# A change to a kernel

A Trainium2 kernel in raw Bass. Each change is traced through the code before it is run; then its result is given, and at the end why.

## The kernel

This version passes the check below.

~~~python
from contextlib import ExitStack
import concourse.bass as bass
import numpy as np
from concourse import mybir
F32 = mybir.dt.float32
BF16 = mybir.dt.bfloat16
I32 = mybir.dt.int32
ALU = mybir.AluOpType
ACT = mybir.ActivationFunctionType
P = 128
SQ = 32
FG = 4
HOT = 5
LOADED = 4
SPLIT = 112
SPLIT_AFTER = [("c", 0), ("c", 2), ("c", 4), ("c", 5)]
PARTS = 3
RING = 2
UNITS = 8
ROWS = 7
QUARTERS = 4
MAX_PIECE = 2048
HIDDEN = 512
def hots(t, n_tiles):
    return HOT - 1 if t == n_tiles - 1 else HOT
def schedule(t, n_tiles):
    if t == 0:
        order = "c0 c1 c2 c3 c4 l0 c5 l1 c6 l2 c7 l3 l4"
    elif t == 1:
        order = "d0 c0 d1 l0 d2 c1 d3 l1 d4 c2 d5 c3 l2 d6 c4 l3 d7 c5 c6 l4 c7"
    elif t < n_tiles - 1:
        order = ("c0 d0 f l0 c1 d1 1.0 1.1 d2 c2 l1 d3 c3 1.2 1.3 d4 c4 l2 d5 c5 2.0 2.1 d6 "
                 "c6 l3 d7 c7 l4")
    elif t == n_tiles - 1:
        order = ("c0 d0 f l0 d1 1.0 d2 l1 1.1 d3 c1 l2 1.2 d4 l3 1.3 d5 d6 2.0 c2 d7 2.1 c3 f+ d0+ 1.0+ 1.1+ "
                 "d1+ c4 1.2+ 1.3+ d2+ c5 d3+ 2.0+ 2.1+ d4+ c6 d5+ c7")
    else:
        order = "d6 d7"
    late = {"c": 0, "l": 0, "d": 1, "f": 2, "1": 2, "2": 2}
    return [(x[0], int(x[1:].strip(".+") or 0), t - late[x[0]] + x.count("+")) for x in order.split()]
def units(t, n_tiles, n_fields):
    h = hots(t, n_tiles)
    n = n_fields - h
    many = UNITS // QUARTERS if t == n_tiles - 1 else UNITS
    n //= UNITS // many
    sizes = [n // many + (k < n % many) for k in range(many)] * (UNITS // many)
    return [range(h + sum(sizes[:k]), h + sum(sizes[:k + 1])) for k in range(UNITS)]
def slot_order(table_rows):
    by_size = sorted(range(len(table_rows)), key=lambda f: (table_rows[f], f))
    hot = sorted(by_size[:HOT])
    return hot + [f for f in range(len(table_rows)) if f not in hot]
def pick_order(fields, n_dense):
    n = len(fields)
    half = n // 2
    def row(slot_a, slot_b):
        a, b = sorted((fields[slot_a], fields[slot_b]))
        return a * (n - 1) - a * (a - 1) // 2 + b - a - 1
    order = []
    for j in range(n - 1):
        for k in range(1, half + 1):
            order.append(row(j, j + k) if j + k < n else row(j + k - n, j + 1))
    order += [n * (n - 1) // 2 + d for d in range(n_dense)]
    rows = np.array(order).reshape(-1, P).T
    columns = np.arange(HIDDEN).reshape(P, -1).T.reshape(-1)
    return rows[:, :, None], columns[None, None, :]
def in_quarters(x):
    by_quarter = x.reshape(QUARTERS, P // QUARTERS, -1, QUARTERS)
    return by_quarter.transpose(3, 1, 0, 2).reshape(P, -1)
def lay_out_ids(ids, fields):
    of_tile = ids[:, fields].reshape(-1, P, len(fields))
    gathered = of_tile.copy()
    h = hots(len(of_tile) - 1, len(of_tile))
    gathered[-1, :, h:] = in_quarters(of_tile[-1, :, h:])
    gathered = gathered.transpose(1, 0, 2).reshape(-1, P)
    looked_up = of_tile[:, :, :HOT].transpose(0, 2, 1).reshape(-1, P)
    return np.ascontiguousarray(np.concatenate([gathered, looked_up]), dtype=np.int32)
def first_rows(_, table_rows, fields):
    begin = np.tile(np.concatenate([[0], np.cumsum(table_rows)])[fields], (P, 1))
    last = begin.copy()
    last[:, HOT - 1:] = in_quarters(begin[:, HOT - 1:])
    return np.concatenate([begin, last]).astype(np.int32)
def dlrm_tower(nc, dense, ids, starts, table, table_rows, fields, w1, b1, w2, b2, w3, out):
    N = starts.shape[1]
    B = dense.shape[0]
    TILES = B // P
    D = table.shape[1]
    ND = dense.shape[1]
    H1, H2 = w1.shape[2], w2.shape[1]
    DC = D // P
    Q = P // SQ
    HALF = N // 2
    F1 = N * HALF
    FC = F1 // P
    C1 = H1 // P
    V = table_rows[fields[0]]
    VC = -(-V // P)
    VP = V // VC
    VH = VC // 2
    DG = SQ // 8
    assert N == SQ and DC == 2 and ND == HALF and H1 == HIDDEN and VP * VC == V and VC % 2 == 0
    assert all(table_rows[f] == V for f in fields[:HOT])
    uses = [(t, kind, k) for period in range(TILES) for kind, k, t in schedule(period, TILES) if kind in "cl"]
    use_no = {use: n for n, use in enumerate(uses)}
    units_of = [units(t, TILES, N) for t in range(TILES)]
    cold = [(t, k) for t in range(TILES) for k in range(UNITS)]
    cold_no = {unit: n for n, unit in enumerate(cold)}
    assert all(max(map(len, of_tile)) <= FG and of_tile[-1][-1] == N - 1 for of_tile in units_of)
    assert sorted(uses) == sorted([(t, "c", k) for t, k in cold]
                                  + [(t, "l", k) for t in range(TILES) for k in range(hots(t, TILES))])
    one_hots = [(0, h) for h in range(hots(0, TILES))]
    one_hots += [(t + 1, k) for t, kind, k in uses if kind == "l" and t + 1 < TILES and k < hots(t + 1, TILES)]
    def first_use(t):
        return min(use_no[use] for use in uses if use[0] == t)
    def uses_until(t, quarter):
        many = UNITS if t < TILES - 1 else UNITS // QUARTERS * (quarter + 1)
        return 1 + max(use_no[use] for use in uses if use[0] == t and (use[1] == "l" or use[2] < many))
    def landed_count(n):
        return 16 * sum(len(units_of[t][k]) for t, k in cold[n % ROWS:n + 1:ROWS])
    with ExitStack() as ctx:
        def sb(name, shape, dt=F32):
            return ctx.enter_context(nc.sbuf_tensor(name, shape, dt))
        def psum(name, shape):
            return ctx.enter_context(nc.psum_tensor(name, shape, F32))
        def sem(name):
            return ctx.enter_context(nc.semaphore(name))
        ids_all = sb("ids_all", [P, TILES, N], I32)
        starts_sb = sb("starts_sb", [P, 2, N], I32)
        rows = [sb(f"rows{r}", [P, FG, D]) for r in range(ROWS)]
        turned = [sb(f"turned{u}", [P, DC, P, N]) for u in range(2)]
        squares = sb("squares", [P, N * N])
        picked = sb("picked", [P, F1])
        dense_sb = sb("dense_sb", [P, TILES, ND])
        feats = sb("feats", [P, FC, P])
        hid1 = sb("hid1", [P, C1, P])
        hid2 = sb("hid2", [P, H2])
        y_all = sb("y_all", [P, TILES])
        y_rows = sb("y_rows", [TILES, P])
        w1_sb = sb("w1_sb", [P, FC, H1])
        w2_sb = sb("w2_sb", [P, C1, H2])
        b1_sb = sb("b1_sb", [P, C1])
        b2_sb = sb("b2_sb", [P, H2])
        w3_sb = sb("w3_sb", [P, H2])
        ident = sb("ident", [P, P])
        flat = turned[1][0:VP].rearrange("p c s f -> p (c s f)")
        loaded = [flat[:, u * VC * D:(u + 1) * VC * D].rearrange("p (v d) -> p v d", d=D) for u in range(LOADED)]
        parts = sb("parts", [VP, PARTS, HOT, VC, D], BF16)
        hot_ids = [sb(f"hot_ids{u}", [P, HOT, P], I32) for u in range(2)]
        one_hot = sb("one_hot", [VP, VC, HOT, P], BF16)
        row_int = sb("row_int", [VP, VC], I32)
        row_no = sb("row_no", [VP, VC])
        ring_ps = [psum(f"ring_ps{k}", [P, DC, FG, P]) for k in range(RING)]
        dots_ps = psum("dots_ps", [P, SQ, N])
        feat_ps = psum("feat_ps", [P, FC, P])
        hid1_ps = feat_ps
        hid2_ps = psum("hid2_ps", [P, H2])
        y_ps = ring_ps[1][0:TILES, 0, 1, :]
        last_feat_ps = [ring_ps[0][:, b, :, :] for b in range(2)]
        last_hid1_ps = [ring_ps[1][:, b, 0, :] for b in range(2)]
        last_hid1_ps += [dots_ps[:, b * HALF:b * HALF + FG, :].rearrange("p g f -> p (g f)") for b in range(2)]
        ids_landed = [sem("first_ids_landed"), sem("ids_landed")]
        rows_known = sem("rows_known")
        weights_landed = sem("weights_landed")
        ends_landed = sem("ends_landed")
        dense_landed = sem("dense_landed")
        ident_zero = sem("ident_zero")
        ident_ready = sem("ident_ready")
        row_ints_made = sem("row_ints_made")
        row_nos_made = sem("row_nos_made")
        table_landed = [sem(f"table_landed{u}") for u in range(LOADED)]
        parts_made_act = sem("parts_made_act")
        parts_made_dve = sem("parts_made_dve")
        hot_ids_landed = [sem(f"hot_ids_landed{u}") for u in range(2)]
        one_hot_made = sem("one_hot_made")
        rows_landed = [sem(f"rows_landed{r}") for r in range(ROWS)]
        ring_ready = sem("ring_ready")
        ring_moved = [sem("ring_moved_dve"), sem("ring_moved_act")]
        dots_ready = sem("dots_ready")
        squared = sem("squared")
        pairs_picked = [sem("pairs_picked_act"), sem("pairs_picked_dve")]
        dense_put = sem("dense_put")
        feat_ready = sem("feat_ready")
        feat_moved = sem("feat_moved")
        last_feat_moved = sem("last_feat_moved")
        hid1_ready = sem("hid1_ready")
        hid1_moved = sem("hid1_moved")
        hid2_ready = sem("hid2_ready")
        hid2_biased = sem("hid2_biased")
        y_made = sem("y_made")
        y_turned = sem("y_turned")
        y_moved = sem("y_moved")
        y_stored = sem("y_stored")
        def made_by(t, h):
            return one_hots.index((t, h)) + 1
        def halves(x):
            return [x[:, u * VH:(u + 1) * VH, :] for u in range(2)]
        def part(k, j):
            return halves(parts[:, k, j, :, :])
        def pick(copy, half):
            j, end = ((0, HALF - 1), (HALF - 1, N - 1))[half]
            flat = squares[:]
            pairs = bass.AP(flat.tensor, flat.offset + (N + 1) * j + 1, [list(flat.ap[0]), [N + 1, end - j], [1, HALF]])
            return copy(picked[:, j * HALF:end * HALF].rearrange("p (j k) -> p j k", k=HALF), pairs)
        block = ctx.enter_context(nc.Block())
        n_rows = P * TILES * N // P
        ids_cold = ids[0:n_rows, :].rearrange("(p a) b -> p (a b)", p=P).rearrange("p (t f) -> p t f", f=N)
        ids_hot = ids[n_rows:, :].rearrange("(t h) s -> t (h s)", h=HOT)
        @block.sync
        def _(sp):
            def load_hot_ids(t):
                sp.dma_start(hot_ids[t % 2][:].rearrange("p h s -> p (h s)"),
                             ids_hot[t:t + 1, :].to_broadcast([P, HOT * P])).then_inc(hot_ids_landed[t % 2], 16)
            def load_table(j):
                if j >= LOADED:
                    sp.wait_ge(parts_made_dve, 4 * (j + 1 - LOADED))
                first = sum(table_rows[:fields[j]])
                rows_of = table[first:first + V, :].rearrange("(p c) d -> p c d", c=VC)
                for p in (slice(0, SPLIT), slice(SPLIT, VP)):
                    sp.dma_start(loaded[j % LOADED][p], rows_of[p], max_dma_last_dim=MAX_PIECE).then_inc(table_landed[j % LOADED], 16)
            sp.dma_start(ids_all[:, 0:1, :], ids_cold[:, 0:1, :]).then_inc(ids_landed[0], 16)
            sp.dma_start(starts_sb[:], starts.rearrange("(u p) f -> p u f", p=P)).then_inc(ids_landed[0], 16)
            load_table(0)
            load_hot_ids(0)
            load_table(1)
            sp.dma_start(ids_all[:, 1:, :], ids_cold[:, 1:, :]).then_inc(ids_landed[1], 16)
            load_hot_ids(1)
            for j in range(2, HOT):
                load_table(j)
            with nc.allow_non_contiguous_dma(reason="a bias column for each partition, a few hundred elements"):
                sp.dma_start(b1_sb[:], b1.rearrange("(p c) -> p c", c=C1)).then_inc(weights_landed, 16)
            sp.dma_start(dense_sb[:], dense.rearrange("(t p) d -> p t d", p=P)).then_inc(dense_landed, 16)
            sp.dma_start(w1_sb[:], w1, max_dma_last_dim=MAX_PIECE).then_inc(weights_landed, 16)
            sp.dma_start(w2_sb[:], w2.rearrange("(p c) n -> p c n", c=C1), max_dma_last_dim=MAX_PIECE).then_inc(weights_landed, 16)
            sp.dma_start(b2_sb[:], b2.rearrange("(a n) -> a n", a=1).to_broadcast([P, H2])).then_inc(ends_landed, 16)
            sp.dma_start(w3_sb[:], w3.rearrange("n a -> a n").to_broadcast([P, H2])).then_inc(ends_landed, 16)
            for t in range(TILES):
                if t + 2 < TILES:
                    sp.wait_ge(one_hot_made, max(made_by(t, h) for h in range(hots(t, TILES))))
                    load_hot_ids(t + 2)
            sp.wait_ge(y_moved, 1)
            sp.dma_start(out.rearrange("(t p) a -> t (p a)", p=P), y_rows[:]).then_inc(y_stored, 16)
            sp.wait_ge(y_stored, 16)
        @block.gpsimd
        def _(pool):
            pool.memset(ident[:], 0.0).then_inc(ident_zero, 1)
            pool.wait_ge(ident_zero, 1)
            pool.affine_select(out=ident[:], in_=ident[:], compare_op=ALU.not_equal, fill=1.0, base=0,
                               pattern=[[-1, P]], channel_multiplier=1).then_inc(ident_ready, 1)
            pool.iota(row_int[:], [[1, VC]], base=0, channel_multiplier=VC).then_inc(row_ints_made, 1)
            for n, (t, k) in enumerate(cold):
                if k == 0 and t < 2:
                    pool.wait_ge(rows_known, 1 + 2 * t)
                if n >= ROWS:
                    before = cold[n - ROWS]
                    pool.wait_ge(ring_ready, DC * (use_no[before[0], "c", before[1]] + 1))
                for a, f in enumerate(units_of[t][k]):
                    pool.indirect_dma_start(
                        rows[n % ROWS][:, a, :], None, table,
                        bass.IndirectOffsetOnAxis(ap=ids_all[:, t, f:f + 1], axis=0),
                    ).then_inc(rows_landed[n % ROWS], 16)
        @block.tensor
        def _(pe):
            def ring_free(use, c):
                if use >= RING:
                    pe.wait_ge(ring_moved[c], use + 1 - RING)
            def turn(t, k):
                use, slots, n = use_no[t, "c", k], units_of[t][k], cold_no[t, k]
                pe.wait_ge(rows_landed[n % ROWS], landed_count(n))
                for c in range(DC):
                    ring_free(use, c)
                    for a in range(len(slots)):
                        last = pe.transpose(ring_ps[use % RING][:, c, a, :], rows[n % ROWS][:, a, c * P:(c + 1) * P], ident[:])
                    last.then_inc(ring_ready, 1)
            def look_up(t, h):
                use = use_no[t, "l", h]
                pe.wait_ge(one_hot_made, made_by(t, h))
                if t < 2:
                    pe.wait_ge(parts_made_dve, 4 * h + 4)
                for c in range(DC):
                    ring_free(use, c)
                    for v in range(VC):
                        for x in range(PARTS):
                            last = pe.matmul(ring_ps[use % RING][:, c, 0, :], parts[:, x, h, v, c * P:(c + 1) * P],
                                             one_hot[:, v, h, :], start=(v == 0 and x == 0),
                                             stop=(v == VC - 1 and x == PARTS - 1))
                    last.then_inc(ring_ready, 1)
            def dots(n, k):
                quarter = k * QUARTERS * DG // SQ
                if k == 0 or n == TILES - 1 and k * DG % (SQ // QUARTERS) == 0:
                    for moved in ring_moved:
                        pe.wait_ge(moved, uses_until(n, quarter))
                if k == 0 and n:
                    pe.wait_ge(squared, 2 * n)
                for g in range(k * DG, (k + 1) * DG):
                    for c in range(DC):
                        for q in range(Q):
                            x = turned[n % 2][:, c, g * Q + q, :]
                            last = pe.matmul(dots_ps[q * SQ:(q + 1) * SQ, g, :], x, x, start=(c == 0), stop=(c == DC - 1))
                if (k + 1) * DG == SQ:
                    last.then_inc(dots_ready, 1)
            def feature(n):
                for half in pairs_picked:
                    pe.wait_ge(half, n + 1)
                pe.wait_ge(dense_put, n + 1)
                if n:
                    pe.wait_ge(hid1_moved, n * C1)
                for c in range(FC):
                    last = pe.transpose(feat_ps[:, c, :], picked[:, c * P:(c + 1) * P], ident[:])
                last.then_inc(feat_ready, 1)
            def layer1(n, m):
                if m == 0:
                    if n == 0:
                        pe.wait_ge(weights_landed, 48)
                    pe.wait_ge(feat_moved, n + 1)
                for c in range(FC):
                    last = pe.matmul(hid1_ps[:, m, :], w1_sb[:, c, m * P:(m + 1) * P], feats[:, c, :],
                                     start=(c == 0), stop=(c == FC - 1))
                if m == C1 - 1:
                    last.then_inc(hid1_ready, 1)
            def layer2(n, u):
                if u == 0:
                    pe.wait_ge(hid1_moved, (n + 1) * C1)
                    if n:
                        pe.wait_ge(y_made, n)
                for c in range(u * C1 // 2, (u + 1) * C1 // 2):
                    last = pe.matmul(hid2_ps[:], hid1[:, c, :], w2_sb[:, c, :], start=(c == 0), stop=(c == C1 - 1))
                if u:
                    last.then_inc(hid2_ready, 1)
            def last_tower(n):
                half = FC // 2
                pe.wait_ge(pairs_picked[0], n + 1)
                for c in range(FC):
                    if c == 1:
                        pe.wait_ge(pairs_picked[1], n + 1)
                        pe.wait_ge(dense_put, n + 1)
                    last = pe.transpose(last_feat_ps[c // half][:, c % half, :], picked[:, c * P:(c + 1) * P], ident[:])
                    if c % half == half - 1:
                        last.then_inc(feat_ready, 1)
                for h in range(2):
                    pe.wait_ge((feat_moved, last_feat_moved)[h], (n + 1, 1)[h])
                    for m in range(C1):
                        for c in range(h * half, (h + 1) * half):
                            last = pe.matmul(last_hid1_ps[m], w1_sb[:, c, m * P:(m + 1) * P], feats[:, c, :],
                                             start=(c == 0), stop=(c == FC - 1))
                        if h:
                            last.then_inc(hid1_ready, 1)
                pe.wait_ge(y_made, n)
                for c in range(C1):
                    pe.wait_ge(hid1_moved, n * C1 + c + 1)
                    last = pe.matmul(hid2_ps[:], hid1[:, c, :], w2_sb[:, c, :], start=(c == 0), stop=(c == C1 - 1))
                last.then_inc(hid2_ready, 1)
                pe.wait_ge(y_made, TILES)
                pe.transpose(y_ps, y_all[:], ident[:]).then_inc(y_turned, 1)
            pe.wait_ge(ident_ready, 1)
            for period in range(TILES + 1):
                for kind, k, t in schedule(period, TILES):
                    if kind == "c":
                        turn(t, k)
                    elif kind == "l":
                        look_up(t, k)
                    elif kind == "d":
                        dots(t, k)
                    elif kind == "f":
                        feature(t)
                    elif kind == "1":
                        layer1(t, k)
                    else:
                        layer2(t, k)
            last_tower(TILES - 1)
        def move_turned(eng, copy, c, t, kind, k):
            use = use_no[t, kind, k]
            eng.wait_ge(ring_ready, DC * use + (1 + c))
            if use == first_use(1):
                eng.wait_ge((parts_made_act, parts_made_dve)[c], 4 * HOT)
            if t > 1 and use == first_use(t):
                eng.wait_ge(dots_ready, t - 1)
            if kind == "l":
                samples, slots, fields_in = slice(0, P), range(k, k + 1), 1
            elif t < TILES - 1:
                samples, slots, fields_in = slice(0, P), units_of[t][k], 1
            else:
                quarter = k * QUARTERS // UNITS
                samples, fields_in = slice(quarter * P // QUARTERS, (quarter + 1) * P // QUARTERS), QUARTERS
                skipped = units_of[t][k][0] - units_of[t][k - k % (UNITS // QUARTERS)][0]
                first = hots(t, TILES) + QUARTERS * skipped
                slots = range(first, first + QUARTERS * len(units_of[t][k]))
            copy(turned[t % 2][:, c, samples, slots[0]:slots[-1] + 1],
                 ring_ps[use % RING][:, c, 0:len(slots) // fields_in, :].rearrange("p a (f s) -> p s (a f)", f=fields_in)
                 ).then_inc(ring_moved[c], 1)
        @block.vector
        def _(dve):
            def make_one_hot(t, h, end):
                dve.wait_ge(hot_ids_landed[t % 2], 16 * (t // 2 + 1))
                for v in range(VC):
                    last = dve.tensor_scalar(one_hot[:, v, h:end, :], hot_ids[t % 2][0:VP, h:end, :], row_no[:, v:v + 1], None, ALU.is_equal)
                last.then_inc(one_hot_made, end - h)
            def split(j):
                halves_of = halves(loaded[j % LOADED])
                for u, x in enumerate(halves_of):
                    dve.wait_ge(parts_made_act, 4 * j + 1 + u)
                    dve.tensor_tensor(x, x, part(0, j)[u], ALU.subtract).then_inc(parts_made_dve, 1)
                for u, x in enumerate(halves_of):
                    dve.wait_ge(parts_made_act, 4 * j + 3 + u)
                    dve.tensor_tensor(part(2, j)[u], x, part(1, j)[u], ALU.subtract).then_inc(parts_made_dve, 1)
            def square(t):
                dve.wait_ge(dots_ready, t + 1)
                if t:
                    dve.wait_ge(pairs_picked[0], t)
                    dve.wait_ge(pairs_picked[1], t)
                for rows_j in (slice(0, HALF), slice(HALF, N)):
                    dve.transpose(squares[:, rows_j.start * N:rows_j.stop * N].rearrange("p (j i) -> p j i", i=N),
                                  dots_ps[:, :, rows_j].rearrange("p s j -> p j s")).then_inc(squared, 1)
                if t:
                    dve.wait_ge(feat_ready, t)
                else:
                    dve.wait_ge(dense_landed, 16)
                dve.tensor_copy(picked[:, F1 - ND:], dense_sb[:, t, :]).then_inc(dense_put, 1)
                dve.wait_ge(squared, 2 * t + 2)
                pick(dve.tensor_copy, 1).then_inc(pairs_picked[1], 1)
            def finish(n):
                dve.wait_ge(hid2_ready, n + 1)
                if n == 0:
                    dve.wait_ge(ends_landed, 32)
                dve.tensor_tensor(hid2_ps[:], hid2_ps[:], b2_sb[:], ALU.add).then_inc(hid2_biased, 1)
                dve.wait_ge(hid2_biased, n + 1)
                dve.scalar_tensor_tensor(hid2[:], hid2_ps[:], 0.0, w3_sb[:], ALU.max, ALU.mult, accum_out=y_all[:, n:n + 1]).then_inc(y_made, 1)
            def starts_of(n, u):
                return starts_sb[:, u:u + 1, :].to_broadcast([P, n, N])
            dve.wait_ge(ids_landed[0], 32)
            dve.tensor_tensor(ids_all[:, 0:1, :], ids_all[:, 0:1, :], starts_of(1, 0), ALU.add).then_inc(rows_known, 1)
            dve.wait_ge(row_ints_made, 1)
            dve.tensor_copy(row_no[:], row_int[:]).then_inc(row_nos_made, 1)
            split(0)
            for period in range(TILES + 1):
                for kind, k, t in schedule(period, TILES):
                    if kind in "cl":
                        move_turned(dve, dve.tensor_copy, 0, t, kind, k)
                    if t == 0 and (kind, k) in SPLIT_AFTER:
                        split(SPLIT_AFTER.index((kind, k)) + 1)
                    if kind == "l" and (t + 1, k) in one_hots:
                        dve.wait_ge(ring_ready, DC * use_no[t, "l", k] + DC)
                        make_one_hot(t + 1, k, k + 1)
                    if kind == "d" and (k + 1) * DG == SQ:
                        square(t)
                    if kind == "2" and k:
                        finish(t)
                    if t == 0 and kind == "c" and k == 1:
                        dve.wait_ge(ids_landed[1], 16)
                        dve.tensor_tensor(ids_all[:, 1:TILES - 1, :], ids_all[:, 1:TILES - 1, :], starts_of(TILES - 2, 0), ALU.add).then_inc(rows_known, 1)
                        dve.tensor_tensor(ids_all[:, TILES - 1:, :], ids_all[:, TILES - 1:, :], starts_of(1, 1), ALU.add).then_inc(rows_known, 1)
                        dve.wait_ge(row_nos_made, 1)
                        make_one_hot(0, 0, hots(0, TILES))
            n = TILES - 1
            dve.wait_ge(feat_ready, TILES + 1)
            dve.tensor_copy(feats[:, FC // 2:, :], last_feat_ps[1][:, 0:FC // 2, :]).then_inc(last_feat_moved, 1)
            finish(n)
            dve.wait_ge(y_turned, 1)
            dve.tensor_copy(y_rows[:].rearrange("t (g q) -> t q g", q=Q), y_ps.rearrange("t (q g) -> t q g", q=Q)).then_inc(y_moved, 1)
        @block.scalar
        def _(act):
            def split(j):
                act.wait_ge(table_landed[j % LOADED], 32 * (j // LOADED + 1))
                halves_of = halves(loaded[j % LOADED])
                for u, x in enumerate(halves_of):
                    act.copy(part(0, j)[u], x).then_inc(parts_made_act, 1)
                for u, x in enumerate(halves_of):
                    act.wait_ge(parts_made_dve, 4 * j + 1 + u)
                    act.copy(part(1, j)[u], x).then_inc(parts_made_act, 1)
            def pick_first(t):
                act.wait_ge(squared, 2 * t + 2)
                if t:
                    act.wait_ge(feat_ready, t)
                pick(act.copy, 0).then_inc(pairs_picked[0], 1)
            def move_feature(n):
                act.wait_ge(feat_ready, n + 1)
                act.copy(feats[:], feat_ps[:]).then_inc(feat_moved, 1)
            def relu1(n):
                act.wait_ge(hid1_ready, n + 1)
                for m in range(C1):
                    act.activation(hid1[:, m, :], hid1_ps[:, m, :], ACT.Relu, bias=b1_sb[:, m:m + 1]).then_inc(hid1_moved, 1)
            split(0)
            for period in range(TILES + 1):
                for kind, k, t in schedule(period, TILES):
                    if kind in "cl":
                        move_turned(act, act.copy, 1, t, kind, k)
                    if t == 0 and (kind, k) in SPLIT_AFTER:
                        split(SPLIT_AFTER.index((kind, k)) + 1)
                    if kind == "d" and (k + 1) * DG == SQ:
                        pick_first(t)
                    if kind == "f":
                        move_feature(t)
                    if kind == "1" and k == C1 - 1:
                        if t == 0:
                            act.wait_ge(weights_landed, 48)
                        relu1(t)
            n = TILES - 1
            act.wait_ge(feat_ready, TILES)
            act.copy(feats[:, 0:FC // 2, :], last_feat_ps[0][:, 0:FC // 2, :]).then_inc(feat_moved, 1)
            for m in range(C1):
                act.wait_ge(hid1_ready, TILES + m)
                act.activation(hid1[:, m, :], last_hid1_ps[m], ACT.Relu, bias=b1_sb[:, m:m + 1]).then_inc(hid1_moved, 1)
def kernel(**inputs):
    import numpy as _np
    import concourse.bacc as _bacc
    from concourse import mybir as _mybir
    from concourse.bass_utils import run_bass_kernel_spmd as _run
    nc = _bacc.Bacc("TRN2", target_bir_lowering=False, num_devices=1)
    n_tables = sum(name.startswith("tbl_") for name in inputs)
    laid = {name: _np.ascontiguousarray(a) for name, a in inputs.items()}
    tables = [laid.pop(f"tbl_{f}") for f in range(n_tables)]
    table_rows = [a.shape[0] for a in tables]
    fields = slot_order(table_rows)
    laid["table"] = _np.concatenate(tables, axis=0)
    laid["ids"] = _np.ascontiguousarray(lay_out_ids(laid["ids"], fields))
    laid["starts"] = _np.ascontiguousarray(first_rows(laid["ids"].shape[1], table_rows, fields))
    n_samples, n_dense = laid["dense_ctx"].shape
    laid["dense_ctx"] = _np.ascontiguousarray(
        laid["dense_ctx"].reshape(n_samples // P, SQ, P // SQ, n_dense).transpose(0, 2, 1, 3).reshape(n_samples, n_dense))
    laid["W_top1"] = _np.ascontiguousarray(laid["W_top1"][pick_order(fields, n_dense)])
    arrays = {f"in_{name}": a for name, a in laid.items()}
    arg = {
        name: nc.dram_tensor(f"in_{name}", a.shape, _mybir.dt.from_np(a.dtype), kind="ExternalInput").ap()
        for name, a in laid.items()
    }
    out = nc.dram_tensor("out_0", (n_samples, 1), _mybir.dt.float32, kind="ExternalOutput").ap()
    dlrm_tower(nc, arg["dense_ctx"], arg["ids"], arg["starts"], arg["table"], table_rows, fields,
               arg["W_top1"], arg["b_top1"], arg["W_top2"], arg["b_top2"], arg["W_top3"], out)
    r = _run(nc, [arrays], core_ids=[0])
    return r.results[0]["out_0"]
~~~

## The check

Each version is built for the chip and then run in the instruction-level simulator with its race detector on. The run must end, and the outputs must be finite and agree with the reference within bounds. A version can fail by a data race, a semaphore race, a deadlock, NaN or inf, wrong values, a read of memory that it has not written, or a refusal by the build. The simulator fills memory that was never written with NaN and refuses most reads of bytes that still belong to an earlier tile.

## Change 1, to the kernel above

~~~diff
--- before.py
+++ after.py
@@ -21,8 +21,16 @@
 QUARTERS = 4
 MAX_PIECE = 2048
 HIDDEN = 512
+LAST_SINGLES = 4
+SINGLE_OF = (3, 5, 7)
+AT_A_TIME = 16
+SINGLES = 4
 def hots(t, n_tiles):
-    return HOT - 1 if t == n_tiles - 1 else HOT
+    return 0 if t == n_tiles - 1 else HOT
+def singles(t, n_tiles, n_fields):
+    if t == n_tiles - 1:
+        return range(LAST_SINGLES)
+    return range(n_fields - (t in SINGLE_OF), n_fields)
 def schedule(t, n_tiles):
     if t == 0:
         order = "c0 c1 c2 c3 c4 l0 c5 l1 c6 l2 c7 l3 l4"
@@ -31,20 +39,23 @@
     elif t < n_tiles - 1:
         order = ("c0 d0 f l0 c1 d1 1.0 1.1 d2 c2 l1 d3 c3 1.2 1.3 d4 c4 l2 d5 c5 2.0 2.1 d6 "
                  "c6 l3 d7 c7 l4")
+        if t in SINGLE_OF:
+            order = order.replace("l4", "s l4")
     elif t == n_tiles - 1:
-        order = ("c0 d0 f l0 d1 1.0 d2 l1 1.1 d3 c1 l2 1.2 d4 l3 1.3 d5 d6 2.0 c2 d7 2.1 c3 f+ d0+ 1.0+ 1.1+ "
+        order = ("c0 d0 f s d1 1.0 d2 1.1 c1 d3 1.2 d4 1.3 d5 d6 2.0 c2 d7 2.1 c3 f+ d0+ 1.0+ 1.1+ "
                  "d1+ c4 1.2+ 1.3+ d2+ c5 d3+ 2.0+ 2.1+ d4+ c6 d5+ c7")
     else:
         order = "d6 d7"
-    late = {"c": 0, "l": 0, "d": 1, "f": 2, "1": 2, "2": 2}
+    late = {"c": 0, "l": 0, "s": 0, "d": 1, "f": 2, "1": 2, "2": 2}
     return [(x[0], int(x[1:].strip(".+") or 0), t - late[x[0]] + x.count("+")) for x in order.split()]
 def units(t, n_tiles, n_fields):
-    h = hots(t, n_tiles)
-    n = n_fields - h
-    many = UNITS // QUARTERS if t == n_tiles - 1 else UNITS
+    last = t == n_tiles - 1
+    begin = LAST_SINGLES if last else hots(t, n_tiles)
+    n = n_fields - hots(t, n_tiles) - len(singles(t, n_tiles, n_fields))
+    many = UNITS // QUARTERS if last else UNITS
     n //= UNITS // many
     sizes = [n // many + (k < n % many) for k in range(many)] * (UNITS // many)
-    return [range(h + sum(sizes[:k]), h + sum(sizes[:k + 1])) for k in range(UNITS)]
+    return [range(begin + sum(sizes[:k]), begin + sum(sizes[:k + 1])) for k in range(UNITS)]
 def slot_order(table_rows):
     by_size = sorted(range(len(table_rows)), key=lambda f: (table_rows[f], f))
     hot = sorted(by_size[:HOT])
@@ -63,21 +74,23 @@
     rows = np.array(order).reshape(-1, P).T
     columns = np.arange(HIDDEN).reshape(P, -1).T.reshape(-1)
     return rows[:, :, None], columns[None, None, :]
+def all_singles(n_tiles, n_fields):
+    return [(t, f) for t in range(n_tiles) for f in singles(t, n_tiles, n_fields)]
 def in_quarters(x):
     by_quarter = x.reshape(QUARTERS, P // QUARTERS, -1, QUARTERS)
     return by_quarter.transpose(3, 1, 0, 2).reshape(P, -1)
 def lay_out_ids(ids, fields):
     of_tile = ids[:, fields].reshape(-1, P, len(fields))
     gathered = of_tile.copy()
-    h = hots(len(of_tile) - 1, len(of_tile))
-    gathered[-1, :, h:] = in_quarters(of_tile[-1, :, h:])
+    gathered[-1, :, LAST_SINGLES:] = in_quarters(of_tile[-1, :, LAST_SINGLES:])
     gathered = gathered.transpose(1, 0, 2).reshape(-1, P)
     looked_up = of_tile[:, :, :HOT].transpose(0, 2, 1).reshape(-1, P)
-    return np.ascontiguousarray(np.concatenate([gathered, looked_up]), dtype=np.int32)
+    single = [of_tile[t, :, f] for t, f in all_singles(len(of_tile), len(fields))]
+    return np.ascontiguousarray(np.concatenate([gathered, looked_up, single]), dtype=np.int32)
 def first_rows(_, table_rows, fields):
     begin = np.tile(np.concatenate([[0], np.cumsum(table_rows)])[fields], (P, 1))
     last = begin.copy()
-    last[:, HOT - 1:] = in_quarters(begin[:, HOT - 1:])
+    last[:, LAST_SINGLES:] = in_quarters(begin[:, LAST_SINGLES:])
     return np.concatenate([begin, last]).astype(np.int32)
 def dlrm_tower(nc, dense, ids, starts, table, table_rows, fields, w1, b1, w2, b2, w3, out):
     N = starts.shape[1]
@@ -99,21 +112,23 @@
     DG = SQ // 8
     assert N == SQ and DC == 2 and ND == HALF and H1 == HIDDEN and VP * VC == V and VC % 2 == 0
     assert all(table_rows[f] == V for f in fields[:HOT])
-    uses = [(t, kind, k) for period in range(TILES) for kind, k, t in schedule(period, TILES) if kind in "cl"]
+    uses = [(t, kind, k) for period in range(TILES) for kind, k, t in schedule(period, TILES) if kind in "cls"]
     use_no = {use: n for n, use in enumerate(uses)}
     units_of = [units(t, TILES, N) for t in range(TILES)]
     cold = [(t, k) for t in range(TILES) for k in range(UNITS)]
+    single = all_singles(TILES, N)
     cold_no = {unit: n for n, unit in enumerate(cold)}
-    assert all(max(map(len, of_tile)) <= FG and of_tile[-1][-1] == N - 1 for of_tile in units_of)
+    assert all(max(map(len, of_tile)) <= FG for of_tile in units_of)
     assert sorted(uses) == sorted([(t, "c", k) for t, k in cold]
-                                  + [(t, "l", k) for t in range(TILES) for k in range(hots(t, TILES))])
+                                  + [(t, "l", k) for t in range(TILES) for k in range(hots(t, TILES))]
+                          + sorted({(t, "s", 0) for t, f in single}))
     one_hots = [(0, h) for h in range(hots(0, TILES))]
     one_hots += [(t + 1, k) for t, kind, k in uses if kind == "l" and t + 1 < TILES and k < hots(t + 1, TILES)]
     def first_use(t):
         return min(use_no[use] for use in uses if use[0] == t)
     def uses_until(t, quarter):
         many = UNITS if t < TILES - 1 else UNITS // QUARTERS * (quarter + 1)
-        return 1 + max(use_no[use] for use in uses if use[0] == t and (use[1] == "l" or use[2] < many))
+        return 1 + max(use_no[use] for use in uses if use[0] == t and (use[1] in "ls" or use[2] < many))
     def landed_count(n):
         return 16 * sum(len(units_of[t][k]) for t, k in cold[n % ROWS:n + 1:ROWS])
     with ExitStack() as ctx:
@@ -126,6 +141,8 @@
         ids_all = sb("ids_all", [P, TILES, N], I32)
         starts_sb = sb("starts_sb", [P, 2, N], I32)
         rows = [sb(f"rows{r}", [P, FG, D]) for r in range(ROWS)]
+        single_rows = [sb(f"single_rows{u}", [P, D]) for u in range(SINGLES)]
+        single_ids = sb("single_ids", [len(single), P], I32)
         turned = [sb(f"turned{u}", [P, DC, P, N]) for u in range(2)]
         squares = sb("squares", [P, N * N])
         picked = sb("picked", [P, F1])
@@ -172,6 +189,8 @@
         hot_ids_landed = [sem(f"hot_ids_landed{u}") for u in range(2)]
         one_hot_made = sem("one_hot_made")
         rows_landed = [sem(f"rows_landed{r}") for r in range(ROWS)]
+        single_ids_landed = sem("single_ids_landed")
+        single_landed = [sem(f"single_landed{u}") for u in range(SINGLES)]
         ring_ready = sem("ring_ready")
         ring_moved = [sem("ring_moved_dve"), sem("ring_moved_act")]
         dots_ready = sem("dots_ready")
@@ -203,12 +222,13 @@
         block = ctx.enter_context(nc.Block())
         n_rows = P * TILES * N // P
         ids_cold = ids[0:n_rows, :].rearrange("(p a) b -> p (a b)", p=P).rearrange("p (t f) -> p t f", f=N)
-        ids_hot = ids[n_rows:, :].rearrange("(t h) s -> t (h s)", h=HOT)
+        ids_hot = ids[n_rows:n_rows + TILES * HOT, :].rearrange("(t h) s -> t (h s)", h=HOT)
+        ids_single = ids[n_rows + TILES * HOT:, :]
+        def load_hot_ids(eng, t):
+            eng.dma_start(hot_ids[t % 2][:].rearrange("p h s -> p (h s)"),
+                          ids_hot[t:t + 1, :].to_broadcast([P, HOT * P])).then_inc(hot_ids_landed[t % 2], 16)
         @block.sync
         def _(sp):
-            def load_hot_ids(t):
-                sp.dma_start(hot_ids[t % 2][:].rearrange("p h s -> p (h s)"),
-                             ids_hot[t:t + 1, :].to_broadcast([P, HOT * P])).then_inc(hot_ids_landed[t % 2], 16)
             def load_table(j):
                 if j >= LOADED:
                     sp.wait_ge(parts_made_dve, 4 * (j + 1 - LOADED))
@@ -216,13 +236,27 @@
                 rows_of = table[first:first + V, :].rearrange("(p c) d -> p c d", c=VC)
                 for p in (slice(0, SPLIT), slice(SPLIT, VP)):
                     sp.dma_start(loaded[j % LOADED][p], rows_of[p], max_dma_last_dim=MAX_PIECE).then_inc(table_landed[j % LOADED], 16)
+            def fetch_single(n):
+                field = fields[single[n][1]]
+                first, count = sum(table_rows[:field]), table_rows[field]
+                of_field = table[first:first + count, :]
+                if n >= SINGLES:
+                    sp.wait_ge(ring_ready, DC * (use_no[single[n - SINGLES][0], "s", 0] + 1))
+                for p in range(0, P, AT_A_TIME):
+                    _, row_of = nc.values_load_multi_w_load_instructions(
+                        single_ids[n:n + 1, p:p + AT_A_TIME], engines=[mybir.EngineType.SP], min_val=0, max_val=count - 1,
+                        skip_runtime_bounds_check_because="an id is a row of its table")
+                    for a in range(AT_A_TIME):
+                        sp.dma_start(single_rows[n % SINGLES][p + a:p + a + 1, :], of_field[bass.ds(row_of[a], 1), :]
+                                     ).then_inc(single_landed[n % SINGLES], 16)
             sp.dma_start(ids_all[:, 0:1, :], ids_cold[:, 0:1, :]).then_inc(ids_landed[0], 16)
             sp.dma_start(starts_sb[:], starts.rearrange("(u p) f -> p u f", p=P)).then_inc(ids_landed[0], 16)
             load_table(0)
-            load_hot_ids(0)
+            load_hot_ids(sp, 0)
             load_table(1)
             sp.dma_start(ids_all[:, 1:, :], ids_cold[:, 1:, :]).then_inc(ids_landed[1], 16)
-            load_hot_ids(1)
+            sp.dma_start(single_ids[:], ids_single).then_inc(single_ids_landed, 16)
+            load_hot_ids(sp, 1)
             for j in range(2, HOT):
                 load_table(j)
             with nc.allow_non_contiguous_dma(reason="a bias column for each partition, a few hundred elements"):
@@ -232,10 +266,9 @@
             sp.dma_start(w2_sb[:], w2.rearrange("(p c) n -> p c n", c=C1), max_dma_last_dim=MAX_PIECE).then_inc(weights_landed, 16)
             sp.dma_start(b2_sb[:], b2.rearrange("(a n) -> a n", a=1).to_broadcast([P, H2])).then_inc(ends_landed, 16)
             sp.dma_start(w3_sb[:], w3.rearrange("n a -> a n").to_broadcast([P, H2])).then_inc(ends_landed, 16)
-            for t in range(TILES):
-                if t + 2 < TILES:
-                    sp.wait_ge(one_hot_made, max(made_by(t, h) for h in range(hots(t, TILES))))
-                    load_hot_ids(t + 2)
+            sp.wait_ge(single_ids_landed, 16)
+            for n in range(len(single)):
+                fetch_single(n)
             sp.wait_ge(y_moved, 1)
             sp.dma_start(out.rearrange("(t p) a -> t (p a)", p=P), y_rows[:]).then_inc(y_stored, 16)
             sp.wait_ge(y_stored, 16)
@@ -269,6 +302,16 @@
                     ring_free(use, c)
                     for a in range(len(slots)):
                         last = pe.transpose(ring_ps[use % RING][:, c, a, :], rows[n % ROWS][:, a, c * P:(c + 1) * P], ident[:])
+                    last.then_inc(ring_ready, 1)
+            def turn_singles(t):
+                use = use_no[t, "s", 0]
+                numbers = [n for n, (of_tile, f) in enumerate(single) if of_tile == t]
+                for n in numbers:
+                    pe.wait_ge(single_landed[n % SINGLES], 16 * P * (n // SINGLES + 1))
+                for c in range(DC):
+                    ring_free(use, c)
+                    for a, n in enumerate(numbers):
+                        last = pe.transpose(ring_ps[use % RING][:, c, a, :], single_rows[n % SINGLES][:, c * P:(c + 1) * P], ident[:])
                     last.then_inc(ring_ready, 1)
             def look_up(t, h):
                 use = use_no[t, "l", h]
@@ -357,6 +400,8 @@
                         turn(t, k)
                     elif kind == "l":
                         look_up(t, k)
+                    elif kind == "s":
+                        turn_singles(t)
                     elif kind == "d":
                         dots(t, k)
                     elif kind == "f":
@@ -375,13 +420,15 @@
                 eng.wait_ge(dots_ready, t - 1)
             if kind == "l":
                 samples, slots, fields_in = slice(0, P), range(k, k + 1), 1
+            elif kind == "s":
+                samples, slots, fields_in = slice(0, P), singles(t, TILES, N), 1
             elif t < TILES - 1:
                 samples, slots, fields_in = slice(0, P), units_of[t][k], 1
             else:
                 quarter = k * QUARTERS // UNITS
                 samples, fields_in = slice(quarter * P // QUARTERS, (quarter + 1) * P // QUARTERS), QUARTERS
                 skipped = units_of[t][k][0] - units_of[t][k - k % (UNITS // QUARTERS)][0]
-                first = hots(t, TILES) + QUARTERS * skipped
+                first = LAST_SINGLES + QUARTERS * skipped
                 slots = range(first, first + QUARTERS * len(units_of[t][k]))
             copy(turned[t % 2][:, c, samples, slots[0]:slots[-1] + 1],
                  ring_ps[use % RING][:, c, 0:len(slots) // fields_in, :].rearrange("p a (f s) -> p s (a f)", f=fields_in)
@@ -432,7 +479,7 @@
             split(0)
             for period in range(TILES + 1):
                 for kind, k, t in schedule(period, TILES):
-                    if kind in "cl":
+                    if kind in "cls":
                         move_turned(dve, dve.tensor_copy, 0, t, kind, k)
                     if t == 0 and (kind, k) in SPLIT_AFTER:
                         split(SPLIT_AFTER.index((kind, k)) + 1)
@@ -479,8 +526,11 @@
                     act.activation(hid1[:, m, :], hid1_ps[:, m, :], ACT.Relu, bias=b1_sb[:, m:m + 1]).then_inc(hid1_moved, 1)
             split(0)
             for period in range(TILES + 1):
+                if period + 2 < TILES and hots(period + 2, TILES):
+                    act.wait_ge(one_hot_made, max(made_by(period, h) for h in range(hots(period, TILES))))
+                    load_hot_ids(act, period + 2)
                 for kind, k, t in schedule(period, TILES):
-                    if kind in "cl":
+                    if kind in "cls":
                         move_turned(act, act.copy, 1, t, kind, k)
                     if t == 0 and (kind, k) in SPLIT_AFTER:
                         split(SPLIT_AFTER.index((kind, k)) + 1)
~~~

### Trace

1. The diff in order.
- Constants `LAST_SINGLES`, `SINGLE_OF`, `AT_A_TIME` and `SINGLES` are added. `hots` becomes 0 for the last tile, and `singles` is new.
- `schedule` gains an "s" use in the tiles of `SINGLE_OF` and in the last tile, whose lookups go away.
- `units`, `lay_out_ids` and `first_rows` shift the last tile's quartered slots to start at 4.
- `uses`, the asserts and `uses_until` admit "s".
- New SBUF: `single_rows` (4 of [128, 256] fp32) and `single_ids`. New semaphores: `single_ids_landed` and `single_landed[4]`.
- `load_hot_ids` takes an engine. Loads for tiles 2 and up leave SP and go to ACT, at the head of each period.
- SP gains `fetch_single`, with register loads and one-row DMAs.
- PE gains `turn_singles`. `move_turned` gains an "s" branch, and DVE and ACT call it for "cls".

2. Index arithmetic in `units`. A middle tile without singles has n = 32 - 5 = 27, giving sizes 4,4,4,3,3,3,3,3 over slots 5..31. With a single, n = 26 and the units end at 30, while slot 31 belongs to the single. In the last tile n = 28, `many` = 2 and n becomes 7, giving sizes 4,3 four times over range 4..31. Every unit fits FG = 4. In the last tile `first` is 4 or 20, so the slots are 4..19 and 20..31, and together with singles 0..3 all 32 are covered. This agrees with `in_quarters` applied from column 4. Does "s" parse? `int("" or 0)` is 0, so the use is (t, "s", 0), as the assert expects. The layout closes.

3. Space. V and D show `loaded` must fit `turned[1]`: 4·VC·256 floats within 8192, so VC is at most 8. At VC = 8, `parts` takes 61440 bytes and `one_hot` 10240; `turned` takes 65536 and `rows` 28672. The remaining tensors come to roughly 34 KB for modest TILES. The new tensors add 4096 + 512 bytes. That gives about 204 KB against about 208 KiB, some 9 KB clear, so no refusal shows here. PSUM allocation is unchanged.

4. `fetch_single`. The first trip has n < 4 and no wait on the ring. `single_ids` is covered by `single_ids_landed` >= 16. There are 128 one-row DMAs of +16 each, so `single_landed` reaches 2048 = 16·P·1, which is exactly PE's wait. For n >= 4 the buffer is reused after `ring_ready` reaches DC·(use+1) for the tile that owned single n-4, which is after both of its transposed halves. The full count is the one the Trainium skill (DMA: Bandwidth & Descriptors) requires, so an intermediate value is not trusted. DRAM source and SBUF destination are legal for SP. The one-row destination starts at partition p+a, which is a DMA operand rather than an engine operand.

5. `turn_singles` and the mover. In the last tile four singles fill `ring_ps[..][:, c, 0:4, :]`. Consecutive numbers modulo 4 are four distinct buffers. The mover reads `0:len(slots)`, which is 4 in the last tile and 1 in a `SINGLE_OF` tile, the same columns PE writes. The mover counts `ring_ready` by `use`, which includes "s". Nothing is left unwritten.

6. The moved loads, on ACT. The lines are now:
`split(0)`, then in the period loop `if period + 2 < TILES and hots(period + 2, TILES):` `act.wait_ge(one_hot_made, max(made_by(period, h) ...))`, and only then `for kind, k, t in schedule(...)`. For period 0, `hots(2, TILES)` is 5 as soon as tile 2 is not the last; the named tiles 3, 5 and 7 point to more tiles than three. `made_by(0, h)` is 1..5, so ACT waits for `one_hot_made` >= 5 before its move of c0 in period 0. Before the change SP did this wait, after its initial loads, and blocked no compute engine.

7. Who raises `one_hot_made` to 5? DVE does, by `make_one_hot(0, 0, hots(0, TILES))`, which sits under `if t == 0 and kind == "c" and k == 1`. What must DVE pass first? It runs `split(0)`, then c0: `move_turned` waits `ring_ready` >= 1, which PE supplies with no wait on ACT since use 0 < RING. Next comes `if t == 0 and (kind, k) in SPLIT_AFTER: split(SPLIT_AFTER.index((kind, k)) + 1)`. ("c", 0) has index 0, so this is `split(1)` on DVE.

8. Can DVE's `split(1)` proceed? Its first line is `dve.wait_ge(parts_made_act, 4 * j + 1 + u)` with j = 1 and u = 0, so the value needed is 5. ACT's `split(0)` makes two increments from `part(0, 0)` and two from `part(1, 0)`, so the total is 4. The fifth comes from ACT's `split(1)`, which stands after ACT's own move of ("c", 0) inside the period 0 schedule, behind the wait of step 6.

9. Could another engine supply either count? `parts_made_act` is incremented only in ACT's `split`, and `one_hot_made` only in DVE's `make_one_hot`. Both waits sit in the instruction stream of the engine that has to move on, and that stream stops there. ACT holds at `one_hot_made` >= 5 with the value 0. DVE holds at `parts_made_act` >= 5 with the value 4. The cycle depends on no timing.

10. Does ACT's `split(0)` finish beforehand, so that the stop lies where stated? It waits `table_landed[0]` >= 32 (two DMAs of 16) and DVE's `parts_made_dve` 1 and 2. DVE reaches those after `ids_landed[0]` >= 32 and `row_ints_made`, both fed by SP and Pool. It completes, and the cycle follows.

11. The others pile up. PE turns c0 and c1, then at use 2 needs `ring_moved[0]` >= 1 (met) and `ring_moved[1]` >= 1, which ACT never gives. SP stops in `load_table(4)` at `parts_made_dve` >= 4·(4+1-4) = 4, if not later: DVE's `split(0)` gives 4, so SP passes it and goes on to the singles, ending at a ring wait or `y_moved`.

12. Any earlier fault? Until the stop, SP's singles write fresh buffers. The hot id loads for tiles 0 and 1 use separate semaphores. Table 4 reuses `loaded[0]` only after the fourth DVE part, so no unordered pair is seen first. The register-load helper's internals are not printed and nothing visible makes it illegal. The certain fault is the ACT/DVE cycle in period 0, and the forecast is a hang.

Verdict before the run: it deadlocks (chance of passing: 3 in 100).

### Result

The version deadlocked.

~~~text
DeadlockException: Deadlock detected!
simulate(): machine quiescent with 20 timeline(s) still parked — deadlock:
  core 0 I-19396: parked on SemWait { wait: SyncWait { sync_type: semaphore, id: 114, ant_name: Some("parts_made_act"), wait_mode: sem_ge_imm, wait_value: Some(5), wait_reg: None }, receive_overhead_ns: 7 }
  core 0 I-20788: parked on SemWait { wait: SyncWait { sync_type: semaphore, id: 118, ant_name: Some("one_hot_made"), wait_mode: sem_ge_imm, wait_value: Some(5), wait_reg: None }, receive_overhead_ns: 4 }
  core 0 I-4733: parked on SemWait { wait: SyncWait { sync_type: semaphore, id: 131, ant_name: Some("ring_ready"), wait_mode: sem_ge_imm, wait_value: Some(104), wait_reg: None }, receive_overhead_ns: 0 }
  core 0 I-8294: parked on SemWait { wait: SyncWait { sync_type: semaphore, id: 102, ant_name: Some("rows_known"), wait_mode: sem_ge_imm, wait_value: Some(3), wait_reg: None }, receive_overhead_ns: 8 }
[cut]
~~~

## Trying a fix

Steps 6 to 9 found this: `one_hot_made` 5 is ACT's wait ahead of period 0, and `parts_made_act` 5 is DVE's in `split(1)`. ACT must move c0 and split before waiting; issuing at each period's end suffices, before the next period's lookups need those ids.

~~~diff
--- before.py
+++ after.py
@@ -527,7 +527,4 @@
             split(0)
             for period in range(TILES + 1):
-                if period + 2 < TILES and hots(period + 2, TILES):
-                    act.wait_ge(one_hot_made, max(made_by(period, h) for h in range(hots(period, TILES))))
-                    load_hot_ids(act, period + 2)
                 for kind, k, t in schedule(period, TILES):
                     if kind in "cls":
@@ -543,4 +540,7 @@
                             act.wait_ge(weights_landed, 48)
                         relu1(t)
+                if period + 2 < TILES and hots(period + 2, TILES):
+                    act.wait_ge(one_hot_made, max(made_by(period, h) for h in range(hots(period, TILES))))
+                    load_hot_ids(act, period + 2)
             n = TILES - 1
             act.wait_ge(feat_ready, TILES)
~~~

At the end of period 0 ACT has made every move and split that DVE needs to reach `make_one_hot`. Each later load still follows the last read of its buffer and precedes the period whose lookups trigger its use. Counts and space do not change. The remaining risk is a fault in the register-loaded single rows, which the hang kept from running to the end; their buffers and counts close on paper. Chance of passing: 85 in 100.

The patched version passed the check.

The run confirms that the moved wait ends the hang and that the single-row path, which the hang kept unfinished, also passes; it was not run on a chip. The patch cures the fault. It gives up earlier issue: each load now waits for ACT's whole period. The block could instead stay at the loop head for later periods and, in period 0, stand behind ACT's `split(1)`.

## Why change 1 failed

The rule comes from the code: each engine's stream stops at its wait, so what stands behind that wait cannot feed the engine waited for. Before the change the wait stood on SP, behind its initial loads, and no DVE step up to `make_one_hot` needed anything that SP issued after it. A chip would hang too, as the Trainium skill (Debugging Trainium Hangs) lists unsatisfiable semaphore waits as a cause; not run.

The trace in hindsight. The forecast was right. Step 8 decided it, with step 6. Step 11 says "SP stops in `load_table(4)`"; the same step then shows that its wait for 4 is met, and the message's `ring_ready` 104 = 2·(51+1) puts SP at single 4, since `single[0]` is tile 3 and its "s" use is number 51. The failing run also shows that the build accepted the space and the register loads. Step 3 rested on unprinted sizes such as VC, H2 and TILES, and step 12 left the helper's internals open; the patched version passed with both unchanged, and no second fault showed. Step 1 is wrong that `units`, `lay_out_ids` and `first_rows` shift the last tile's quartered slots to start at 4: before the change `hots` gave `HOT - 1` = 4 there and `first_rows` used `HOT - 1`, so they started at 4 already; what changes is that slots 0 to 3 become singles instead of lookups. This has no part in the deadlock.

To carry over. When a wait moves from one engine's stream to another's, list what the new engine still has to issue after the wait, in each period where the wait stands, and check whether the engine that raises the semaphore needs any of it first, directly or through a third engine.
